# A change to a kernel

A Trainium2 kernel in Tile. Each change is traced through the code before it is run; then its result is given, and at the end why.

## The inputs

From the reference program:

~~~python
kernel_name = 'mk_adaln_d1_jaxref_r8_9aa6c8'
~~~

The reference program's inputs, by name, type and shape:

~~~text
L0_attn_u: float32 [4, 512, 256]
L0_attn_W_in: float32 [4640, 256]
L0_attn_conv_w: float32 [4352, 1, 4]
L0_attn_conv_b: float32 [4352]
L0_attn_z_bias: float32 [256]
L0_attn_D: float32 [32]
L0_attn_W_out: float32 [256, 256]
L0_ffn_W1: float32 [1024, 256]
L0_ffn_W2: float32 [256, 1024]
L0_ffn_W3: float32 [1024, 256]
L0_c: float32 [4, 256]
L0_wmod: float32 [256, 1536]
~~~

## The kernel

This version passes the check below.

~~~python
from contextlib import ExitStack
from heapq import heappop, heappush
from itertools import count
import ml_dtypes
import numpy as np
import concourse.bacc as bacc
import concourse.bass as bass
import concourse.tile as tile
from concourse import mybir
from concourse.bass_utils import run_bass_kernel_spmd
F32 = mybir.dt.float32
F32R = mybir.dt.float32r
BF16 = mybir.dt.bfloat16
AF = mybir.ActivationFunctionType
ALU = mybir.AluOpType
PSUM = bass.MemoryType.PSUM
DRAM = bass.MemoryType.DRAM
NB, S, DM = 4, 512, 256
NH, HD = 32, 8
Q = 64
NC = S // Q
HF = 1024
EPS = 1e-5
BF = ml_dtypes.bfloat16
def mamba_ffn(tc, ctx, u, c_t, wmod, win_t, cw, cb, zb, dsk, wo_t, w13_t, w2_t,
              k_ident, k_reset, k_dl, k_dr, k_had, k_own, out):
    nc = tc.nc
    ve, ac, gp, pe = nc.vector, nc.scalar, nc.gpsimd, nc.tensor
    E = ctx.enter_context
    NL = 6
    E(tc.manual_schedule(engines={mybir.EngineType.SP}))
    const = E(tc.tile_pool(name="const", bufs=1))
    wk = E(tc.tile_pool(name="wk", bufs=2))
    dram = E(tc.tile_pool(name="dram", bufs=1, space=DRAM))
    ps_p = E(tc.tile_pool(name="ps_p", bufs=3, space=PSUM))
    ps_m = E(tc.tile_pool(name="ps_m", bufs=3, space=PSUM))
    ps_1 = E(tc.tile_pool(name="ps_1", bufs=1, space=PSUM))
    agenda, now, ids = [], [0], count()
    def at_time(t, fn, *args):
        heappush(agenda, (t, next(ids), fn, args))
    def after(dt, fn, *args):
        at_time(now[0] + dt, fn, *args)
    def cload(src, shape, name, eng=nc.scalar):
        t = const.tile(shape, F32, name=name)
        eng.dma_start(t, src)
        return t
    def work(shape, name, tag, bufs=2, dtype=F32):
        return wk.tile(shape, dtype, name=name, tag=tag, bufs=bufs)
    def mtile(shape, name):
        return ps_m.tile(shape, F32, name=name, tag="m")
    def ptile(name):
        return ps_p.tile([128, S], F32, name=name, tag="p")
    def load_x(which, b, src, step=4):
        t = work([128, 4, DM], f"x{which}{b}", "x", 1)
        for n in range(0, 4, step):
            nc.sync.dma_start(t[:, n : n + step], src[:, n : n + step])
        return t
    def tok_rows(ap):
        return ap.rearrange("(t p) d -> p t d", p=128)
    x_in = {0: load_x(0, 0, tok_rows(u[0]), 2)}
    neghalf = const.tile([128, 4], F32, name="neghalf")
    gp.memset(neghalf, -0.5)
    warm = const.tile([128, 4], F32, name="warm")
    ac.activation(warm, neghalf, AF.Tanh)
    last = {}
    def behind(*engines):
        stack = ExitStack()
        for e in engines:
            stack.enter_context(tc.issue_after(last[e].ins))
        return stack
    idle = const.tile([128, S], BF16, name="idle")
    ve.memset(idle, 0.0)
    def keep_warm(n, ps):
        for _ in range(n):
            last[pe] = pe.matmul(ps, idle[:, :128], idle, start=True, stop=True)
    keep_warm(14, ptile("warm0"))
    c_sb = cload(c_t.rearrange("(k p) b -> p k b", p=128), [128, 2, NB], "c_sb")
    msc = const.tile([128, 8, NB], F32, name="msc")
    gdr = dram.tile([NB, 2, DM], F32, name="gdr")
    th = const.tile([128, 2, NB], F32, name="th")
    ac.activation(th, c_sb, AF.Tanh, scale=0.5)
    sc = const.tile([128, 2, NB], F32, name="sc")
    gp.tensor_tensor(sc, th, c_sb, ALU.mult)
    gp.tensor_tensor(sc, sc, c_sb, ALU.add)
    gp.tensor_scalar(sc, sc, 0.5, None, ALU.mult)
    def load_mod(grp, eng, *tag):
        t = wms[grp] = work([128, 2, DM], f"wm{grp}", *tag)
        eng.dma_start(t, wmod[:, DM * grp : DM * grp + DM].rearrange("(k p) c -> p k c", p=128))
        return t
    wms = {}
    for grp in (0, 1):
        load_mod(grp, nc.sync, "bt", 6)
    ident = cload(k_ident, [128, 128], "ident", nc.sync)
    def modulation(which):
        pm = mtile([128, 4, NB], f"pm{which}")
        for w in range(2):
            wm = wms[3 * which + w]
            for k in range(2):
                for kk in range(2):
                    pe.matmul(pm[:, 2 * w + k], wm[:, kk, 128 * k : 128 * k + 128], sc[:, kk],
                              start=(kk == 0), stop=(kk == 1))
        ve.tensor_copy(msc[:, 4 * which : 4 * which + 2], pm[:, 0:2])
        ve.tensor_scalar(msc[:, 4 * which + 2 : 4 * which + 4], pm[:, 2:4], 1.0, None, ALU.add)
    def gates():
        pg = mtile([128, 512], "pg")
        for n, grp in enumerate((2, 5)):
            wm = wms[grp]
            for kk in range(2):
                pe.matmul(pg[:NB, 256 * n : 256 * n + 256], sc[:, kk], wm[:, kk],
                          start=(kk == 0), stop=(kk == 1))
        gr = work([NB, 512], "gr", "l", NL)
        sg = work([NB, 512], "sg", "l", NL)
        ve.tensor_scalar(sg, pg[:NB], 0.0, 2.0, ALU.is_ge, ALU.mult)
        ac.activation(gr, pg[:NB], AF.Abs)
        ve.tensor_scalar(gr, gr, 0.25, None, ALU.max)
        ve.scalar_tensor_tensor(gr, sg, -1.0, gr, ALU.add, ALU.mult)
        after(2, nc.sync.dma_start, gdr, gr.rearrange("b (n d) -> b n d", n=2))
    modulation(0)
    def load_gate(which, b):
        t = work([128, DM], f"gate{which}{b}", "gate")
        nc.sync.dma_start(t, bass.AP(gdr.tensor, gdr.offset + (2 * b + which) * DM, [[0, 128], [1, DM]]))
        return t
    hzb = const.tile([128, 2], F32, name="hzb")
    xpad = const.tile([128, 2, NC, 4, 32], F32, name="xpad")
    sts = [const.tile([128, NC - 1, 4, 32], F32, name=f"sts{pp}") for pp in range(2)]
    xwz = const.tile([128, 4, 16, 2, 8], F32, name="xwz")
    for t in (xpad, *sts):
        gp.memset(t, 0.0)
    dls = [const.tile([94, 8, 128], BF16, name=f"dl{n}") for n in range(2)]
    drs = [const.tile([94, 4, S], BF16, name=f"dr{n}") for n in range(2)]
    kdl = const.tile([94, 128], BF16, name="kdl")
    kdr = const.tile([94, S], BF16, name="kdr")
    def spread_constants(n):
        ve.tensor_copy(dls[n], kdl.unsqueeze(1).to_broadcast([94, 8, 128]))
        ve.tensor_copy(drs[n][:88], kdr[:88].unsqueeze(1).to_broadcast([88, 4, S]))
    def fetch(src, c0, width, name, tag="stage", bufs=3):
        ts = []
        for k in range(2):
            t = work([128, width], f"{name}{k}_{c0}", tag, bufs)
            nc.sync.dma_start(t, src[128 * k : 128 * k + 128, c0 : c0 + width])
            ts.append(t)
        return ts
    def split(dst, c0, width, ts, e=ac):
        for k, t in enumerate(ts):
            d = dst[:, :, k, c0 : c0 + width]
            if e is ac:
                ac.activation(d[:, 0], t, AF.Copy)
            else:
                ve.tensor_copy(d[:, 0], t)
            gp.tensor_tensor(d[:, 1], t, d[:, 0].bitcast(F32), ALU.subtract)
    wa = const.tile([128, 2, 32], F32, name="wa")
    wxz = {}
    wo = const.tile([128, 2, 2, DM], F32R, name="wo")
    wq = {}
    def fetch_quad(n, half, **kw):
        return fetch(win_t[:, 544 + 1024 * n : 544 + 1024 * n + 1024], 512 * half, 512, f"wq{n}", **kw)
    def split_quad(n, half, ts, e=ac):
        if half == 0:
            wq[n] = work([128, 2, 2, 1024], f"wq{n}", "wq", 2, F32R)
        split(wq[n], 512 * half, 512, ts, e)
    def load_quad(n, half):
        split_quad(n, half, fetch_quad(n, half))
    def fetch_xz(i, **kw):
        return fetch(win_t[:, 256 * i : 256 * i + 256], 0, 256, f"wxz{i}", **kw)
    def split_xz(i, ts, e=ac):
        wxz[i] = work([128, 2, 2, 256], f"wxz{i}", "wxz", 1, F32R)
        split(wxz[i], 0, 256, ts, e)
    def load_wo():
        for k in range(2):
            st = work([128, 512], f"wo{k}", "stage", 3)
            nc.sync.dma_start(st[:, :DM], wo_t[128 * k : 128 * k + 128])
            ve.tensor_scalar(st[:, :DM], st[:, :DM], 0.5, None, ALU.mult)
            ve.tensor_copy(wo[:, 0, k], st[:, :DM])
            gp.tensor_tensor(wo[:, 1, k], st[:, :DM], wo[:, 0, k].bitcast(F32), ALU.subtract)
    w2d = dram.tile([128, 8, 2, DM], F32, name="w2d")
    w2s = {}
    def prepare_w2(cc):
        src, dst = [work([128, 8, 64], f"w2{v}{cc}", "stage", 3) for v in "ab"]
        nc.sync.dma_start(src, w2_t[cc])
        for h in (1, 2, 4):
            v = "p (x two h) d -> p two x h d"
            s_, d_ = src.rearrange(v, two=2, h=h), dst.rearrange(v, two=2, h=h)
            ve.tensor_tensor(d_[:, 0], s_[:, 0], s_[:, 1], ALU.add)
            gp.tensor_tensor(d_[:, 1], s_[:, 0], s_[:, 1], ALU.subtract)
            src, dst = dst, src
        w2s[cc] = src
    def finish_w2(cc):
        src = w2s.pop(cc)
        ph = mtile([128, 8, 64], f"hd{cc}")
        pe.matmul(ph, had, src, start=True, stop=True)
        hi, lo = [work([128, 8, 64], f"w2{v}{cc}", "stage", 3, F32R) for v in ("hi", "lo")]
        ac.activation(hi, ph, AF.Copy)
        ve.tensor_tensor(lo, ph, hi.bitcast(F32), ALU.subtract)
        for v, t in enumerate((hi, lo)):
            after(1, nc.sync.dma_start, w2d[:, :, v, 64 * cc : 64 * cc + 64], t.bitcast(F32))
    PASSES = ((0, 0), (0, 1), (1, 0))
    TERMS = [(0, 0, 0), (1, 0, 0), (0, 0, 1), (1, 0, 1), (0, 1, 0), (0, 1, 1)]
    def proj(ps, w, c0, ht):
        for n, (a, b, k) in enumerate(TERMS):
            last[pe] = pe.matmul(ps, w[:, a, k, c0 : c0 + 128], ht[k][:, b], start=(n == 0), stop=(n == 5))
    class Chain:
        def __init__(self):
            self.before = None
        def matmul(self, *args, **kw):
            with ExitStack() as order:
                if self.before is not None:
                    order.enter_context(tc.issue_after(self.before.ins))
                self.before = pe.matmul(*args, **kw)
    def normalize(b, which, x):
        mv = work([128, 4, 2], f"mv{which}{b}", "mv")
        rs = work([128, 4], f"rs{which}{b}", "rs")
        xn = work([128, 4, DM], f"xn{which}{b}", "xn", 1)
        for t in range(4):
            bs = work([128, 6], f"bs{which}{b}{t}", "bs")
            ve.bn_stats(bs, x[:, t])
            ve.bn_aggr(mv[:, t], bs)
        ve.tensor_scalar(rs, mv[:, :, 1], EPS, None, ALU.add)
        last[gp] = gp.tensor_tensor(rs, rs, neghalf, ALU.pow)
        if (b, which) == (0, 0):
            for t in range(4):
                ve.tensor_scalar(xn[:, t], x[:, t], mv[:, t, 0:1], rs[:, t : t + 1], ALU.subtract, ALU.mult)
            return xn
        nm = work([128, 4], f"nm{which}{b}", "nm")
        ve.scalar_tensor_tensor(nm, mv[:, :, 0], -1.0, rs, ALU.mult, ALU.mult)
        for t in range(4):
            ac.activation(xn[:, t], x[:, t], AF.Identity, bias=nm[:, t : t + 1], scale=rs[:, t : t + 1])
        return xn
    def modulate(b, which, xn):
        sh = [msc[:, 4 * which + k, b : b + 1] for k in range(2)]
        scl = [msc[:, 4 * which + 2 + k, b : b + 1] for k in range(2)]
        pts = [mtile([128, S], f"pt{which}{b}{k}") for k in range(2)]
        for t in range(4):
            for k in range(2):
                last[pe] = pe.transpose(pts[k][:, 128 * t : 128 * t + 128], xn[:, t, 128 * k : 128 * k + 128], ident)
        full = [work([128, S], f"hf{which}{b}{k}", "hf") for k in range(2)]
        hts = [work([128, 2, S], f"ht{which}{b}{k}", "ht", 6, F32R) for k in range(2)]
        ac.activation(hts[0][:, 0], pts[0], AF.Identity, bias=sh[0], scale=scl[0])
        for k in (1, 0):
            ve.tensor_scalar(full[k], pts[k], scl[k], sh[k], ALU.mult, ALU.add)
        last[ac] = ac.activation(hts[1][:, 0], pts[1], AF.Identity, bias=sh[1], scale=scl[1])
        e = ve if (which, b) == (0, 0) else gp
        for k in range(2):
            last[e] = e.tensor_tensor(hts[k][:, 1], full[k], hts[k][:, 0].bitcast(F32), ALU.subtract)
        return full, hts
    def spill(name, tiles):
        d = dram.tile([128, 2, 2, S], F32, name=name)
        for k in range(2):
            after(2, nc.sync.dma_start, d[:, k], tiles[k].bitcast(F32))
        return d
    def refill(name, d):
        ts = []
        for k in range(2):
            t = work([128, 2, S], f"{name}{k}", "ht", 6, F32R)
            nc.sync.dma_start(t.bitcast(F32), d[:, k])
            ts.append(t)
        return ts
    ht, htd, h2d, x2d, ygd = {}, {}, {}, {}, {}
    wdec, p_dr, p_dr3, p_end = {}, {}, {}, {}
    xns, fulls, phss, dfs = {}, {}, {}, {}
    def prologue(b, part, fill=None):
        if part == 0:
            if b not in x_in:
                x_in[b] = load_x(0, b, tok_rows(u[b]))
            with behind(*(["conv"] if b else [])):
                xns[b] = normalize(b, 0, x_in.pop(b))
        elif part == 1:
            fulls[b], ht[0, b] = modulate(b, 0, xns.pop(b))
            htd[b] = spill(f"htd{b}", ht[0, b])
        elif part == 2:
            full = fulls.pop(b)
            acc = mtile([128, 3, 128], f"pa{b}")
            pa, sums, rest = acc[:, 0], acc[:, 1], acc[:, 2]
            for k in range(2):
                for t in range(4):
                    last[pe] = pe.matmul(pa[32 * t : 32 * t + 32], wa[:, k], full[k][:, 128 * t : 128 * t + 128],
                              start=(k == 0), stop=(k == 1), skip_group_check=True, tile_position=(0, 32 * t))
            e = work([128, 128], f"spe{b}", "spe", 1)
            ac.activation(e, pa, AF.Abs)
            ac.activation(e, e, AF.Exp, scale=-1.0)
            last[ac] = ac.activation(e, e, AF.Ln, bias=1.0)
            if fill:
                fill()
            ve.scalar_tensor_tensor(pa, pa, 0.0, e, ALU.max, ALU.add)
            ve.tensor_tensor_scan(sums, reset, pa, 0.0, ALU.mult, ALU.subtract)
            parts = work([128, 3, 128], f"parts{b}", "parts", 1, BF16)
            ve.tensor_copy(parts[:, 0], sums)
            ve.tensor_tensor(rest, sums, parts[:, 0], ALU.subtract)
            ve.tensor_copy(parts[:, 1], rest)
            last[ve] = ve.tensor_tensor(parts[:, 2], rest, parts[:, 1], ALU.subtract)
            phs = phss[b] = work([128, 128], f"phs{b}", "phs", 1)
            ac.activation(phs, sums, AF.Copy)
            p_dr3[b] = dram.tile([NH, 3, S], BF16, name=f"p3{b}")
            p_dr[b] = dram.tile([NH, S], F32, name=f"pd{b}")
            p_end[b] = dram.tile([NH, NC], F32, name=f"pend{b}")
            nc.sync.dma_start(p_dr3[b].rearrange("h r (t l) -> t h r l", t=4), parts)
            after(1, write_sums, b, phs)
        elif part == 3:
            phs = phss.pop(b)
            df = dfs[b] = work([128, 128], f"df{b}", "df", 1)
            p_c = phs.rearrange("p (c l) -> p c l", l=Q)
            ve.tensor_tensor(df.rearrange("p (c l) -> p c l", l=Q), p_c[:, :, Q - 1 :].to_broadcast([128, 2, Q]),
                             p_c, ALU.subtract)
            ac.activation(df, df, AF.Exp)
        else:
            pw = mtile([128, 128], f"pw{b}")
            pe.transpose(pw, dfs.pop(b), ident)
            wdec[b] = const.tile([128, 4, 2, NH], F32, name=f"wd{b}")
            for q in range(2):
                ac.activation(wdec[b][:, :, q], pw.rearrange("p (t h) -> p t h", h=NH), AF.Copy,
                              scale=own[:, 0, 8 * q : 8 * q + 1])
    def write_sums(b, phs):
        nc.sync.dma_start(p_dr[b].rearrange("h (t l) -> t h l", t=4), phs)
        for t in range(4):
            nc.sync.dma_start(p_end[b][:, 2 * t : 2 * t + 2], phs[32 * t : 32 * t + 32, Q - 1 :: Q])
    def conv(ps, tl, dst):
        w = cw_sb[:, tl]
        ac.activation(dst, ps, AF.Identity, bias=cb_sb[:, tl : tl + 1], scale=w[:, 3:4])
        v = work([128, S], "cv", "cv", 3)
        last[ac] = ac.activation(v, ps, AF.Copy, scale=w[:, 0:1])
        ve.scalar_tensor_tensor(dst[:, 1:], ps[:, : S - 1], w[:, 2:3], dst[:, 1:], ALU.mult, ALU.add)
        last["conv"] = ve.scalar_tensor_tensor(dst[:, 2:], ps[:, : S - 2], w[:, 1:2], dst[:, 2:], ALU.mult, ALU.add)
        last[gp] = gp.tensor_tensor(dst[:, 3:], dst[:, 3:], v[:, : S - 3], ALU.add)
    units = [(i, b) for i in range(2) for b in range(NB)]
    NP = 64
    LOOK_P = 1
    AHEAD = 2
    T = dict(
        attend=0.12, turn_b=0.13, prep_l=-1.31, proj_b=-1.11, proj_c=-1, load_d=-3.13,
        states=-0.03, intra=0.1, turn=1.47, inter=2.53,
        x_proj=1.32, x0=-1.5, x1=2.12, x2=3.46, x3=3.77, gate_z=5.89, fin0=3.54, fin1=3.96, fin2=4.99, fin3=6.63,
        pro0=-11.83, pro1=-7.06, pro2=-4.93, pro3=-4.48, pro4=-3.88, next_ht=-3.77, pro04=0.27,
        quads=1.55, xz1=32.3, wo=19.68, mod=18.99, w2=40.89, wf0=56.74, wf1=62.02, wf2=62.29,
        load_w2=63.01, w2tag=1, w2gp=0, first_h2=59.14, lag=4.89, next_h2=-2.27,
    )
    def where(k):
        i, b = units[k // 8]
        return i, b, (k // 4) % 2, k % 4
    lts, bcs, ccs, bts, exs, des, xcs, xds, dcs, stt, pys, zts = ({} for _ in range(12))
    def load_d(m):
        n, pp = divmod(m, 2)
        i, b = units[n]
        t = p_dr3[b]
        if pp == 0:
            src = bass.AP(t.tensor, t.offset + 16 * i * 3 * S, [[Q, 3 * NC], [3 * S, 16], [1, Q]])
            nc.sync.dma_start(dls[n % 2][64:88], src)
        src = bass.AP(t.tensor, t.offset + (16 * i + 2 * pp) * 3 * S, [[S, 6], [12 * S, 4], [1, S]])
        nc.sync.dma_start(drs[pp][88:94], src)
    def prep_l(k):
        i, b, pp, g = where(k)
        pl = mtile([128, S], f"pl{k}")
        pe.matmul(pl, dls[k // 8 % 2][:, 2 * g + pp], drs[pp][:, g], start=True, stop=True)
        lts[k] = work([128, S], f"l{k}", "l", NL)
        ac.activation(lts[k], pl, AF.Exp)
    def project(k, half):
        i, b, pp, g = where(k)
        w = wq[2 * i + pp]
        tl = 2 + 8 * (2 * i + pp) + 2 * g
        dct, nm, nb = ((bcs, "bc", 3), (ccs, "cc", 8))[half]
        pb = ptile(f"p{nm}{k}")
        proj(pb, w, 256 * g + 128 * half, ht[i, b])
        dct[k] = work([128, S], f"{nm}{k}", nm, nb)
        conv(pb, tl + half, dct[k])
    def attend(k):
        ks = (k - 1, k)
        pgs = [mtile([128, S], f"pG{n}") for n in ks]
        chain = Chain()
        for c in range(NC):
            for n, pg in list(zip(ks, pgs))[::-1]:
                for j in range(2):
                    i, o = 64 * j, 64 * (j ^ (n % 2))
                    r, l = slice(i, i + 64), slice(Q * c, Q * c + Q)
                    chain.matmul(pg[o : o + 64, l], bcs[n][r, l], ccs[n][r, l], start=True, stop=True,
                                 tile_position=(i, o))
        for n, pg in zip(ks, pgs):
            ve.tensor_tensor(lts[n], pg, lts[n], ALU.mult)
    def turn_b(k):
        bc = bcs[k]
        pt = mtile([128, 4, 128], f"bT{k}")
        for t in range(4):
            pe.transpose(pt[:, t], bc[:, 128 * t : 128 * t + 128], ident)
        bts[k] = work([128, 4, 128], f"bt{k}", "bt", 6)
        ac.activation(bts[k], pt, AF.Copy)
    def x_fetch(n):
        i, b = units[n]
        exs[n] = work([128, S], f"ex{n}", "ex")
        nc.sync.dma_start(exs[n], bass.AP(p_dr[b].tensor, p_dr[b].offset + 16 * i * S, [[S, 16], [0, 8], [1, S]]))
        des[n] = work([128, 16, NC], f"de{n}", "de", 1)
        nc.sync.dma_start(des[n], bass.AP(p_end[b].tensor, p_end[b].offset + 16 * i * NC,
                                          [[0, 128], [NC, 16], [1, NC]]))
    def x_part1(n):
        with behind(ac):
            x_decays(n)
    def x_decays(n):
        ex = exs[n]
        ac.activation(ex, ex, AF.Exp)
        de = work([128, 16, NC], f"dx{n}", "dx", 1)
        ac.activation(de.rearrange("p (a g j) c -> p a g (j c)", a=2, g=4),
                      des.pop(n).rearrange("p (g a j) c -> p a g (j c)", a=2, g=4), AF.Exp)
        ac.activation(de[:, :, 0:1], de[:, :, 0:1], AF.Copy, scale=0.0)
        dc = dcs[n] = work([128, 16, HD, NC], f"dc{n}", "dc", 1)
        ac.activation(dc, de.unsqueeze(2).to_broadcast([128, 16, HD, NC]), AF.Copy)
    def x_proj(n):
        i, b = units[n]
        px = ptile(f"px{n}")
        proj(px, wxz[i], 0, ht[i, b])
        xcs[n] = work([128, S], f"xc{n}", "xc")
        conv(px, i, xcs[n])
    def x_part2(n):
        xds[n] = []
        for hf in range(2):
            xd = work([128, 4, 2, Q], f"xd{n}{hf}", "xd", 2)
            xch = xcs[n][:, 256 * hf : 256 * hf + 256].rearrange("p (c l) -> p c l", l=Q)
            ac.activation(xd, xch.unsqueeze(2).to_broadcast([128, 4, 2, Q]), AF.Copy)
            xds[n].append(xd)
    def x_part3(n):
        i, b = units[n]
        for hf, xd in enumerate(xds.pop(n)):
            pt = mtile([128, 4, 128], f"xt{n}{hf}")
            for c in range(4):
                pe.transpose(pt[:, c], xd[:, c].rearrange("p r l -> p (r l)"), ident)
            v = xpad[:, :, 4 * hf : 4 * hf + 4, :, :16].rearrange("p a c g x -> p a (c g) x")
            v = bass.AP(v.tensor, v.offset, [v.ap[0], [v.ap[1][0] + 16, 2], *v.ap[2:]])
            ve.tensor_tensor(v, pt.rearrange("p c (g a x) -> p a (c g) x", g=4, a=2),
                             own[:, 0].unsqueeze(1).unsqueeze(1).to_broadcast([128, 2, 16, 16]), ALU.mult)
            for t in range(2):
                ve.tensor_tensor(xwz[:, 2 * hf + t].rearrange("p h q x -> p q h x"),
                                 pt[:, 2 * t : 2 * t + 2].rearrange("p q (h x) -> p q h x", x=8),
                                 wdec[b][:, 2 * hf + t, :, 16 * i : 16 * i + 16]
                                 .unsqueeze(3).to_broadcast([128, 2, 16, 8]), ALU.mult)
    def states(m):
        pp = m % 2
        pst = mtile([128, 4, 128], f"ps{m}")
        for t in range(4):
            for g in range(4):
                pe.matmul(pst[32 * g : 32 * g + 32, t], xwz[:, t, 4 * g + 2 * pp : 4 * g + 2 * pp + 2].rearrange("p h q x -> p (h q x)"),
                          bts[4 * m + g][:, t], start=True, stop=True, tile_position=(0, 32 * g))
        for g in range(4):
            bts.pop(4 * m + g)
        stt[m] = work([128, 4, 128], f"st{m}", "st", 1)
        ac.activation(stt[m], pst, AF.Copy)
    def intra(m):
        n, pp = divmod(m, 2)
        if pp == 0:
            pys[n] = (ps_1.tile([128, S], F32, name=f"py{n}", tag="y"),
                      ps_1.tile([128, S], F32, name=f"pi{n}", tag="yi"))
        py = pys[n][0]
        for c in range(NC):
            for g in range(4):
                l = slice(Q * c, Q * c + Q)
                pe.matmul(py[32 * g : 32 * g + 32, l], xpad[:, pp, c, g], lts[4 * m + g][:, l],
                          start=(pp == 0 and c == 0), stop=(pp == 1), skip_group_check=True,
                          tile_position=(0, 32 * g))
        for g in range(4):
            lts.pop(4 * m + g)
    def turn_states(m):
        n, pp = divmod(m, 2)
        st = stt.pop(m)
        pt = mtile([128, 4, 16, NC], f"sT{m}")
        for t in range(4):
            pe.transpose(pt[:, :, :, 2 * t : 2 * t + 2].rearrange("p g (h x) q -> p (g h) q x", h=2), st[:, t], ident)
        sn = work([128, 4, 16, NC], f"sn{m}", "xd", 2)
        ve.tensor_tensor_scan(sn.rearrange("p g x c -> p (g x c)"),
                              dcs[n][:, 8 * pp : 8 * pp + 8].rearrange("p h x c -> p (h x c)"),
                              pt.rearrange("p g x c -> p (g x c)"), 0.0, ALU.mult, ALU.add)
        o = 16 * pp
        gp.tensor_tensor(sts[pp][:, :, :, o : o + 16].rearrange("p c g x -> p g x c"), sn[:, :, :, : NC - 1],
                         own.unsqueeze(3).to_broadcast([128, 4, 16, NC - 1]), ALU.mult)
    def inter(m):
        n, pp = divmod(m, 2)
        pi = pys[n][1]
        for c in range(1, NC):
            for g in range(4):
                l = slice(Q * c, Q * c + Q)
                pe.matmul(pi[32 * g : 32 * g + 32, l], sts[pp][:, c - 1, g], ccs[4 * m + g][:, l],
                          start=(pp == 0 and c == 1), stop=(pp == 1), skip_group_check=True,
                          tile_position=(0, 32 * g))
        for g in range(4):
            ccs.pop(4 * m + g)
    def gate_z(n):
        i, b = units[n]
        pz = ptile(f"pz{n}")
        proj(pz, wxz[i], 128, ht[i, b])
        zt = work([128, S], f"zt{n}", "zt", 1)
        zz = work([128, S], f"zz{n}", "zz", 1)
        ac.activation(zt, pz, AF.Tanh, bias=hzb[:, i : i + 1], scale=0.5)
        ac.activation(zz, pz, AF.Identity, bias=zb_sb[:, i : i + 1])
        ve.scalar_tensor_tensor(zt, zt, 1.0, zz, ALU.add, ALU.mult)
        zts[n] = zt
    def gate_y(n):
        i, b = units[n]
        ex, xc, zt = exs.pop(n), xcs.pop(n), zts.pop(n)
        py, pi = pys.pop(n)
        ve.tensor_tensor(ex[:, Q:], ex[:, Q:], pi[:, Q:], ALU.mult)
        ve.scalar_tensor_tensor(xc, xc, d_sb[:, i : i + 1], py, ALU.mult, ALU.add)
        gp.tensor_tensor(xc[:, Q:], xc[:, Q:], ex[:, Q:], ALU.add)
        gp.tensor_tensor(xc, xc, zt, ALU.mult)
        yg = work([128, 2, S], f"yg{n}", "yg", 1, F32R)
        ac.activation(yg[:, 0], xc, AF.Copy)
        gp.tensor_tensor(yg[:, 1], xc, yg[:, 0].bitcast(F32), ALU.subtract)
        return yg
    def out_project(b, ygs, ga, x):
        for t2 in range(2):
            po = mtile([128, 2, DM], f"po{b}{t2}")
            for t in range(2):
                tok = slice(128 * (2 * t2 + t), 128 * (2 * t2 + t) + 128)
                m = 0
                for k in range(2):
                    for a, w_ in PASSES:
                        pe.matmul(po[:, t], ygs[k][:, a, tok], wo[:, w_, k], start=(m == 0), stop=(m == 5))
                        m += 1
            tmp = work([128, 2, DM], f"ot{b}{t2}", "ot", 2)
            ve.tensor_tensor(tmp, po, ga.unsqueeze(1).to_broadcast([128, 2, DM]), ALU.mult)
            gp.tensor_tensor(x[:, 2 * t2 : 2 * t2 + 2], x[:, 2 * t2 : 2 * t2 + 2], tmp, ALU.add)
    ygt, gat = {}, {}
    def finish_unit(n, part):
        i, b = units[n]
        if part == 0:
            if i == 1:
                x_in[b] = load_x(1, b, tok_rows(u[b]))
                gat[b] = load_gate(0, b)
                ygt[0, b] = work([128, 2, S], f"yr{b}", "yr", 1, F32R)
                nc.sync.dma_start(ygt[0, b].bitcast(F32), ygd[b])
            ygt[i, b] = gate_y(n)
            if i == 0:
                ygd[b] = dram.tile([128, 2, S], F32, name=f"ygd{b}")
                after(2, nc.sync.dma_start, ygd[b], ygt.pop((0, b)).bitcast(F32))
        elif i == 1 and part == 1:
            out_project(b, [ygt.pop((k, b)) for k in range(2)], gat.pop(b), x_in[b])
            x2d[b] = dram.tile([128, 4, DM], F32, name=f"x2d{b}")
            after(1, nc.sync.dma_start, x2d[b], x_in[b])
        elif i == 1 and part == 2:
            xns[b] = normalize(b, 1, x_in.pop(b))
        elif i == 1 and part == 3:
            _, h2 = modulate(b, 1, xns.pop(b))
            h2d[b] = spill(f"h2d{b}", h2)
    wf = {}
    def load_ffn(h, *c0s):
        if 0 in c0s:
            wf[h] = work([128, 2, 2, 1024], f"wf{h}", "wq", 2, F32R)
        for c0 in c0s:
            split(wf[h], c0, 512, fetch(w13_t[:, 1024 * h : 1024 * h + 1024], c0, 512, f"wf{h}"))
    early = dict(tag="cc", bufs=8)
    q00 = fetch_quad(0, 0, **early)
    nc.sync.dma_start(wa, win_t[:, 512:544].rearrange("(k p) c -> p k c", p=128))
    cw_sb = cload(cw, [128, 34, 4], "cw_sb", nc.sync)
    cb_sb = cload(cb, [128, 34], "cb_sb", nc.sync)
    fxz = fetch_xz(0, **early)
    reset = cload(k_reset, [128, 128], "reset", nc.sync)
    q01 = fetch_quad(0, 1, **early)
    nc.sync.dma_start(kdl, k_dl)
    nc.sync.dma_start(kdr, k_dr)
    q10 = fetch_quad(1, 0, **early)
    zb_sb = cload(zb, [128, 2], "zb_sb", nc.sync)
    d_sb = cload(dsk, [128, 2], "d_sb", nc.sync)
    own = cload(k_own, [128, 4, 16], "own", nc.sync)
    q11 = fetch_quad(1, 1)
    had = cload(k_had, [128, 128], "had", nc.sync)
    prologue(0, 0)
    split_quad(0, 0, q00)
    prologue(0, 1)
    with behind(pe):
        keep_warm(8, ptile("warm1"))
    x_in[1] = load_x(0, 1, tok_rows(u[1]))
    def split_more():
        with behind(ve):
            split_xz(0, fxz, ve)
            spread_constants(0)
        with behind(ac):
            split_quad(0, 1, q01)
    prologue(0, 2, split_more)
    with behind(gp):
        gp.tensor_scalar(hzb, zb_sb, 0.5, None, ALU.mult)
    load_d(0)
    for k in range(AHEAD):
        for half in range(2):
            with behind(pe, ve):
                project(k, half)
        if k == 1:
            with behind(ac):
                split_quad(1, 0, q10)
    with behind(pe):
        x_proj(0)
    with behind(ac):
        split_quad(1, 1, q11)
    with behind(pe):
        keep_warm(10, ptile("warm2"))
    prologue(0, 3)
    with behind(pe):
        for k in range(LOOK_P):
            prep_l(k)
    h2 = {}
    w2h = []
    def ffn_up(b, f):
        w = wf[f // 4]
        p1, p3 = ptile(f"f1{b}{f}"), ptile(f"f3{b}{f}")
        proj(p1, w, 256 * (f % 4), h2[b])
        proj(p3, w, 256 * (f % 4) + 128, h2[b])
        t = work([128, S], f"ft{b}{f}", "bt", 6)
        ac.activation(t, p1, AF.Tanh, scale=0.5)
        ve.scalar_tensor_tensor(t, t, 1.0, p1, ALU.add, ALU.mult)
        ve.tensor_tensor(t, t, p3, ALU.mult)
        hi = work([128, S], f"fh{b}{f}", "cc", 8, F32R)
        lo = work([128, S], f"fl{b}{f}", "cc", 8, F32R)
        ac.activation(hi, t, AF.Copy)
        (ve if (b, f) == (NB - 1, 7) else gp).tensor_tensor(lo, t, hi.bitcast(F32), ALU.subtract)
        return hi, lo
    def ffn_down(b, f, hid, pds):
        for t in range(4):
            tok = slice(128 * t, 128 * t + 128)
            for m, (a, w_) in enumerate(PASSES):
                last[pe] = pe.matmul(pds[t // 2][:, t % 2], hid[a][:, tok], w2h[f][:, w_],
                          start=(f == 0 and t % 2 == 0 and m == 0), stop=(f == 7 and m == 2),
                          skip_group_check=True)
    def ffn_out(b, pds, gb, x2):
        w = 1 if b == NB - 1 else 2
        for t in range(0, 4, w):
            e = ve if b == NB - 1 and t >= 2 else gp
            o = work([128, 2, DM], f"fo{b}{t}", "ot", 2)
            pd = pds[t // 2][:, t % 2 : t % 2 + w]
            ve.tensor_tensor(o[:, :w], pd, gb.unsqueeze(1).to_broadcast([128, w, DM]), ALU.mult)
            e.tensor_tensor(x2[:, t : t + w], x2[:, t : t + w], o[:, :w], ALU.add)
            nc.sync.dma_start(tok_rows(out[b])[:, t : t + w], x2[:, t : t + w])
    hid, pds, x2, gb = {}, {}, {}, {}
    def up(s_):
        hid[s_] = ffn_up(s_ // 8, s_ % 8)
    def down(s_):
        b, f = divmod(s_, 8)
        if f == 0:
            pds[b] = [ps_1.tile([128, 2, DM], F32, name=f"pd{v}{b}", tag=v) for v in ("y", "yi")]
        ffn_down(b, f, hid.pop(s_), pds[b])
    def load_out(b):
        x2[b], gb[b] = load_x(2, b, x2d[b]), load_gate(1, b)
    def out_ffn(b):
        ffn_out(b, pds.pop(b), gb.pop(b), x2.pop(b))
    def load_w2():
        for f in range(8):
            t = work([128, 2, DM], f"w2h{f}", *(("w2h", 8) if T["w2tag"] else ("l", NL) if f < NL else ("bc", 3)), F32R)
            if T["w2gp"]:
                gp.dma_start(t, w2d[:, f])
            else:
                nc.sync.dma_start(t.bitcast(F32), w2d[:, f])
            w2h.append(t)
    def next_h2(b):
        h2[b] = refill(f"h2{b}", h2d[b])
    def next_ht(b):
        ht[1, b] = refill(f"hr{b}", htd[b])
    def next_mods(*grps):
        for grp in grps:
            load_mod(grp, nc.sync, "stage", 3)
    def preload(b):
        x_in[b] = load_x(0, b, tok_rows(u[b]))
    def xz1():
        split_xz(1, fetch_xz(1))
    for m in range(16):
        at_time(4 * m + 4 + T["states"], states, m)
        at_time(4 * m + 4 + T["intra"], intra, m)
        at_time(4 * m + 4 + T["turn"], turn_states, m)
        at_time(4 * m + 4 + T["inter"], inter, m)
        if m:
            at_time(4 * m + T["load_d"], load_d, m)
    for k in range(NP):
        if k % 2:
            at_time(k + T["attend"], attend, k)
        at_time(k + T["turn_b"], turn_b, k)
        if k >= AHEAD:
            at_time(k + T["proj_b"], project, k, 0)
            at_time(k + T["proj_c"], project, k, 1)
        if k >= LOOK_P:
            at_time(k + T["prep_l"], prep_l, k)
    for n, (i, b) in enumerate(units):
        if n:
            at_time(8 * n + T["x_proj"], x_proj, n)
        at_time(8 * n + T["x0"] if n else 1.2, x_fetch, n)
        if i == 0 and n > 1:
            at_time(8 * n + T["pro0"] - 2.5, preload, b)
        at_time(8 * n + T["x1"], x_part1, n)
        at_time(8 * n + T["x2"], x_part2, n)
        at_time(8 * n + T["x3"], x_part3, n)
        at_time(8 * n + T["gate_z"], gate_z, n)
        for part in range(4):
            at_time(8 * n + 8 + T[f"fin{part}"], finish_unit, n, part)
        if n and i == 0:
            for part in range(5):
                at_time(8 * n + T[f"pro{part}"], prologue, b, part)
        if i == 1:
            at_time(8 * n + T["next_ht"], next_ht, b)
    at_time(T["pro04"], prologue, 0, 4)
    def spread_second():
        with behind("conv"):
            spread_constants(1)
    at_time(0.3, spread_second)
    for (n, half), t in zip(((2, 0), (2, 1), (3, 0), (3, 1)), (27, 28, 31, 32)):
        at_time(t + T["quads"], load_quad, n, half)
    at_time(T["xz1"], xz1)
    at_time(T["wo"], load_wo)
    for n, grps in enumerate(((3, 4), (2, 5))):
        at_time(T["mod"] + 3 * n, next_mods, *grps)
        at_time(T["mod"] + 3 * n + 2, *((modulation, 1), (gates,))[n])
    for cc in range(4):
        at_time(T["w2"] + 5 * cc, prepare_w2, cc)
        at_time(T["w2"] + 5 * cc + 3, finish_w2, cc)
    at_time(T["wf0"], load_ffn, 0, 0)
    at_time(T["wf1"], load_ffn, 0, 512)
    at_time(T["wf2"], load_ffn, 1, 0, 512)
    at_time(T["load_w2"], load_w2)
    for s_ in range(8 * NB):
        at_time(NP + s_ + 0.8, up, s_)
        at_time(NP + s_ + T["lag"], down, s_)
    for b in range(NB):
        at_time(NP + 8 * b + T["lag"] + 4.1, load_out, b)
        at_time(NP + 8 * b + T["lag"] + 7.05, out_ffn, b)
        at_time(NP + 8 * b + T["next_h2"] if b else T["first_h2"], next_h2, b)
    while agenda:
        now[0], _, fn, args = heappop(agenda)
        fn(*args)
def _constants():
    p = np.arange(128)
    reset = np.tile((p % Q != 0).astype(np.float32), (128, 1))
    l, c = np.arange(S) % Q, np.arange(S) // Q
    dl = np.zeros((94, 128), BF)
    dl[:64] = np.arange(64)[:, None] == (p % Q)[None, :]
    dr = np.zeros((94, S), BF)
    dr[:64] = np.where(l[None, :] < np.arange(64)[:, None], -1e30, 0.0)
    for part in range(3):
        dr[64 + 8 * part : 72 + 8 * part] = -1.0 * (np.arange(NC)[:, None] == c[None, :])
        for j in range(2):
            dl[88 + 3 * j + part] = p // Q == j
    had = np.array([[1.0]])
    while had.shape[0] < 128:
        had = np.block([[had, had], [had, -had]])
    own = (p // 64)[:, None, None] ^ (np.arange(4) % 2)[None, :, None] == (np.arange(16) // 8)[None, None, :]
    return dict(k_own=own.astype(np.float32), k_ident=np.eye(128, dtype=np.float32), k_reset=reset, k_dl=dl, k_dr=dr,
                k_had=(had / 64.0).astype(np.float32))
def kernel(L0_attn_u, L0_attn_W_in, L0_attn_conv_w, L0_attn_conv_b, L0_attn_z_bias, L0_attn_D, L0_attn_W_out,
           L0_ffn_W1, L0_ffn_W2, L0_ffn_W3, L0_c, L0_wmod):
    A = lambda v: np.ascontiguousarray(np.asarray(v))
    w_in = np.asarray(L0_attn_W_in)
    order = []
    for i in range(2):
        for pp in range(2):
            for g in range(4):
                for base in (256, 2304):
                    h = 16 * i + 4 * g + 2 * pp
                    n = np.arange(128)
                    order.append(base + 64 * h + (n ^ 64 if g % 2 else n))
    order = np.concatenate(order)
    z = 4352
    rows = np.concatenate([np.arange(128), z + np.arange(128), 128 + np.arange(128), z + 128 + np.arange(128),
                           np.arange(4608, 4640), order])
    crow = np.concatenate([np.arange(256), order])
    chan = lambda v: A(v.reshape(-1, 128).T)
    arrays = dict(
        u=A(L0_attn_u),
        c_t=A(np.asarray(L0_c).T),
        wmod=A(L0_wmod),
        win_t=A(w_in[rows].T),
        cw=A(np.asarray(L0_attn_conv_w)[crow, 0].reshape(34, 128, 4).transpose(1, 0, 2)),
        cb=chan(np.asarray(L0_attn_conv_b)[crow]),
        zb=chan(np.asarray(L0_attn_z_bias)),
        dsk=chan(np.repeat(np.asarray(L0_attn_D), HD)),
        wo_t=A(np.asarray(L0_attn_W_out).T),
        w13_t=A(np.stack([np.asarray(w).reshape(8, 128, DM) for w in (L0_ffn_W1, L0_ffn_W3)], 1).reshape(2 * HF, DM).T),
        w2_t=A(np.asarray(L0_ffn_W2).reshape(4, 64, 8, 128).transpose(0, 3, 2, 1)),
        **_constants(),
    )
    nc = bacc.Bacc("TRN2", target_bir_lowering=False, num_devices=1)
    aps = {n: nc.dram_tensor(n, v.shape, BF16 if v.dtype == BF else F32, kind="ExternalInput").ap() for n, v in arrays.items()}
    out = nc.dram_tensor("out_y", (NB, S, DM), F32, kind="ExternalOutput").ap()
    with tile.TileContext(nc, schedule_with_timeline_sim=True, auto_bufs=True) as tc:
        with ExitStack() as ctx:
            mamba_ffn(tc, ctx, out=out, **aps)
    nc.finalize()
    r = run_bass_kernel_spmd(nc, [arrays], core_ids=[0])
    return r.results[0]["out_y"]
~~~

## The check

Each version is built for the chip and then run in the instruction-level simulator with its race detector on. The run must end, and the outputs must be finite and agree with the reference within bounds. A version can fail by a data race, a semaphore race, a deadlock, NaN or inf, wrong values, a read of memory that it has not written, or a refusal by the build. The simulator fills memory that was never written with NaN and refuses most reads of bytes that still belong to an earlier tile. Tile gives a tile its slot at its first write; tiles of one tag take their slots in the order in which the code first writes them, while other ready work may be reordered; a deadlock over slots is found when the kernel is built.

## Change 1, to the kernel above

~~~diff
--- before.py
+++ after.py
@@ -27,7 +27,7 @@
     nc = tc.nc
     ve, ac, gp, pe = nc.vector, nc.scalar, nc.gpsimd, nc.tensor
     E = ctx.enter_context
-    NL = 6
+    NL = 3
     E(tc.manual_schedule(engines={mybir.EngineType.SP}))
     const = E(tc.tile_pool(name="const", bufs=1))
     wk = E(tc.tile_pool(name="wk", bufs=2))
@@ -349,8 +349,9 @@
         i, b, pp, g = where(k)
         pl = mtile([128, S], f"pl{k}")
         pe.matmul(pl, dls[k // 8 % 2][:, 2 * g + pp], drs[pp][:, g], start=True, stop=True)
-        lts[k] = work([128, S], f"l{k}", "l", NL)
-        ac.activation(lts[k], pl, AF.Exp)
+        if k % 2 == 0:
+            lts[k // 2] = work([128, 2, S], f"l{k}", "l", NL)
+        ac.activation(lts[k // 2][:, k % 2], pl, AF.Exp)
     def project(k, half):
         i, b, pp, g = where(k)
         w = wq[2 * i + pp]
@@ -361,18 +362,19 @@
         dct[k] = work([128, S], f"{nm}{k}", nm, nb)
         conv(pb, tl + half, dct[k])
     def attend(k):
-        ks = (k - 1, k)
-        pgs = [mtile([128, S], f"pG{n}") for n in ks]
-        chain = Chain()
-        for c in range(NC):
-            for n, pg in list(zip(ks, pgs))[::-1]:
-                for j in range(2):
-                    i, o = 64 * j, 64 * (j ^ (n % 2))
-                    r, l = slice(i, i + 64), slice(Q * c, Q * c + Q)
-                    chain.matmul(pg[o : o + 64, l], bcs[n][r, l], ccs[n][r, l], start=True, stop=True,
-                                 tile_position=(i, o))
-        for n, pg in zip(ks, pgs):
-            ve.tensor_tensor(lts[n], pg, lts[n], ALU.mult)
+        lt = lts[k // 2]
+        for half in range(2):
+            pg = mtile([128, 2, S // 2], f"pG{k}{half}")
+            chain = Chain()
+            for c in range(NC // 2):
+                for n in (k, k - 1):
+                    for j in range(2):
+                        i, o = 64 * j, 64 * (j ^ (n % 2))
+                        l = Q * (NC // 2 * half + c)
+                        chain.matmul(pg[o : o + 64, n % 2, Q * c : Q * c + Q], bcs[n][i : i + 64, l : l + Q],
+                                     ccs[n][i : i + 64, l : l + Q], start=True, stop=True, tile_position=(i, o))
+            l = slice(S // 2 * half, S // 2 * half + S // 2)
+            ve.tensor_tensor(lt[:, :, l], pg, lt[:, :, l], ALU.mult)
     def turn_b(k):
         bc = bcs[k]
         pt = mtile([128, 4, 128], f"bT{k}")
@@ -447,11 +449,11 @@
         for c in range(NC):
             for g in range(4):
                 l = slice(Q * c, Q * c + Q)
-                pe.matmul(py[32 * g : 32 * g + 32, l], xpad[:, pp, c, g], lts[4 * m + g][:, l],
+                pe.matmul(py[32 * g : 32 * g + 32, l], xpad[:, pp, c, g], lts[2 * m + g // 2][:, g % 2, l],
                           start=(pp == 0 and c == 0), stop=(pp == 1), skip_group_check=True,
                           tile_position=(0, 32 * g))
-        for g in range(4):
-            lts.pop(4 * m + g)
+        for g in range(2):
+            lts.pop(2 * m + g)
     def turn_states(m):
         n, pp = divmod(m, 2)
         st = stt.pop(m)
~~~

### Trace

1. The diff in order.
- `NL = 6` becomes `NL = 3`: slot count of tag "l" in pool wk, which `gr` and `sg` in `gates` also use.
- `prep_l`: one tile `[128, 2, S]` per pair k//2, allocated at even k; the Exp writes half `k % 2`.
- `attend`: two PSUM tiles `[128, S]`, one per n, become two tiles `[128, 2, S // 2]`, one per half of the sequence, each holding both n. There is a new `Chain` per half and one multiply per half.
- `intra`: reads `lts[2 * m + g // 2][:, g % 2, l]` and pops two pairs instead of four tiles.

2. Space. Tag "l" was 6 × 512 × 4 = 12288 bytes per partition, and is now 3 × 1024 × 4 = 12288. `gr` and `sg` (2048 bytes each) fit a 4096-byte slot. `load_w2` with `w2tag=1` takes tag "w2h", so its `NL` branch is dead. The new pG tile is 2 × 256 × 4 = 2048 bytes, exactly one bank, of the three "m" slots.

3. Indices of the pairs. k=0 writes pair 0 half 0; k=1 writes pair 0 half 1. `attend(1)` takes `lts[0]`, and `pg[.., n % 2, ..]` puts n=1 in half 1 and n=0 in half 0, matching. `intra(0)` with g=0..3 reads pairs 0,0,1,1 at halves 0,1,0,1. For m=5, g=2: pair 11 half 0, which is k=22 = 4·5+2. Last, m=15, g=3: pair 31 half 1, k=63. All agree. `prep_l(k)` runs at k−1.31 and `attend(k)` at k+0.12, so both halves are written before the multiply.

4. Columns in `attend`. half=1, c=3: l = 64·(4+3) = 448, so the operands read 448:512 and the output columns are 192:256 of that n. The multiply covers `lt[:, :, 256:512]`. Every column of pg is written in both halves of the partitions: n even gives o = 0, 64 and n odd gives o = 64, 0. No unwritten PSUM is read. The multiply has one PSUM input and one SBUF input with equal shapes [128,2,256], which is legal on VectorE.

5. Slots of tag "l": do three pairs suffice? Pair p is first written at 2p−1.31; `intra(m)`, at 4m+4.1, releases 2m and 2m+1. Pair 2m+2 comes at 4m+2.69 and pair 2m+3 at 4m+4.69. So before `intra(m)` exactly three are live, and the next request comes after the release in code order.

6. `gates` runs at 18.99+5 = 23.99. Pairs 10, 11 and 12 (12 came at 22.69) hold all three slots, and `intra(5)`, which releases 10 and 11, is at 24.1, later in the code. Is this a cycle? `sg` and `gr` wait for `intra(5)`. `intra(5)` needs the products of `attend(21)` and `attend(23)` (23.12), xpad from `x_part3(2)` (19.77), and py of unit 2, already held. None touches `sg`, `gr` or an "m" tile allocated after `pg`. Only SP is scheduled by hand, so PE work that is ready may pass the waiting writes. `intra(5)` runs, and two slots come free.

7. Afterwards pair 13 (24.69) needs one slot: `sg` ends with the `scalar_tensor_tensor` of `gates`. Pair 14 (26.69) needs another: `gr` ends with the gdr DMA queued at 25.99, ahead of it in code. Before that DMA on SP stands `load_d(7)` at 24.87, which waits on reads of `drs[1]` by `prep_l(20..23)`, all earlier. No cycle is seen.

8. PSUM banks in `attend`, old form. For k=1 the order per c was n=1: (i,o) = (0,64), (64,0) into one bank; n=0: (0,0), (64,64) into another. In the first bank, partitions 64–127 were written only by row tile 0 and partitions 0–63 only by row tile 64; in the second, the reverse. Each bank × quadrant therefore had one row tile.

9. New form, k=1, half=0, c=0, all into the single bank of pG10:
- n=1, j=0: rows 0–63, partitions 64–127, columns 256:320.
- n=1, j=1: rows 64–127, partitions 0–63, columns 256:320.
- n=0, j=0: rows 0–63, partitions 0–63, columns 0:64.
- n=0, j=1: rows 64–127, partitions 64–127, columns 0:64.
The second and third are different row tiles writing partitions 0–63 of the same bank, back to back. The first and fourth do the same on 64–127.

10. Does anything order them? `chain.matmul` adds `tc.issue_after(self.before.ins)`, an edge on the same engine without a semaphore, so it fixes issue order only. Tile likewise gives two TensorE instructions queue order only, which does not suffice across row tiles. The Trainium skill's page on PSUM states that different row tiles cannot access the same bank at the same time, that software must synchronise them, and that such writes into one bank × quadrant were measured to raise the collision error, at 4 or more fp32 columns per matmul. The width here is 64. The page on TensorE states that matmuls on distinct row groups start about 4 ns apart and run concurrently, so the overlap is the normal case. Disjoint columns do not help, since the conflict goes by bank and quadrant.

11. `start=True` on each matmul clears status bits over the shared bank × quadrant, but each matmul is its own group with `stop=True` and nothing accumulates in pG. Later clears do not touch the data, so this yields no wrong sum.

12. Weighing. Indices, shapes, space and the slot order of "l" hold, with `gates` the tightest place and free of a cycle. What remains is the merged pG bank: writes from row tiles 0 and 64 into the same quadrants, ordered by issue alone, from `attend(1)` onward and on every later pair. The forecast is a PSUM bank conflict between TensorE writes, reported as a data race; the doubt is whether the check follows conflicts between two instructions of one engine.

Verdict before the run: it fails with a data race (chance of passing: 23 in 100).

### Result

The version failed with a data race.

~~~text
PsumBankConflict: PSUM bank conflict (core 0): PE WRITE(pG10_473) and the earlier PE WRITE(pG10_473) both use PSUM bank 5, partitions 0-31, and nothing orders them: the earlier instruction is PE instruction #157 and engine PE is only synchronized with PE instructions through #141. PSUM collision: two Tensor Engine matmuls from different row tiles (stationary operands at SBUF partitions 64 and 0, tiling mode 64x64) write the same PSUM bank quadrant (partitions 0-63 and 0-63) without ordering. The PE array runs different row tiles of one tiling mode concurrently; on trn2 this is NRT error 1004 (PSUM_COLLISION) at 4 or more fp32 columns per matmul and silently wrong sums at 1-2 columns.
Prior Instruction I-475 :  PE Matmult out=[dt.float32@pG10_473_set+256:[[512, 64], [1, 64]]] in=[dt.float32@cc1_326_set+32768:[[512, 64], [1, 64]], dt.float32@bc1_312_set+32768:[[512, 64], [1, 64]]] start_tensor_calc=True stop_tensor_calc=True tile_size=(64, 64) tile_position=(64, 0) 
Current Instruction I-476 :  PE Matmult out=[dt.float32@pG10_473_set:[[512, 64], [1, 64]]] in=[dt.float32@cc0_298_set:[[512, 64], [1, 64]], dt.float32@bc0_284_set:[[512, 64], [1, 64]]] start_tensor_calc=True stop_tensor_calc=True tile_size=(64, 64) tile_position=(0, 0) 
~~~

## Trying a fix

Steps 9 and 10 found it: I-475 and I-476 are step 9's second and third matmuls, row tiles 64 and 0 into `pG10_473`, bank 5; #157 lies beyond #141. Dropping the odd-group flip, also in `order` and `own`, gives each quadrant one row tile and keeps the halved pair tiles.

~~~diff
--- before.py
+++ after.py
@@ -370,5 +370,5 @@
                 for n in (k, k - 1):
                     for j in range(2):
-                        i, o = 64 * j, 64 * (j ^ (n % 2))
+                        i = o = 64 * j
                         l = Q * (NC // 2 * half + c)
                         chain.matmul(pg[o : o + 64, n % 2, Q * c : Q * c + Q], bcs[n][i : i + 64, l : l + Q],
@@ -731,5 +731,5 @@
     while had.shape[0] < 128:
         had = np.block([[had, had], [had, -had]])
-    own = (p // 64)[:, None, None] ^ (np.arange(4) % 2)[None, :, None] == (np.arange(16) // 8)[None, None, :]
+    own = np.tile((p // 64)[:, None, None] == (np.arange(16) // 8)[None, None, :], (1, 4, 1))
     return dict(k_own=own.astype(np.float32), k_ident=np.eye(128, dtype=np.float32), k_reset=reset, k_dl=dl, k_dr=dr,
                 k_had=(had / 64.0).astype(np.float32))
@@ -745,5 +745,5 @@
                     h = 16 * i + 4 * g + 2 * pp
                     n = np.arange(128)
-                    order.append(base + 64 * h + (n ^ 64 if g % 2 else n))
+                    order.append(base + 64 * h + n)
     order = np.concatenate(order)
     z = 4352
~~~

Rows 0-63 now write only partitions 0-63 and rows 64-127 only 64-127, for both parities. `order` feeds weights and convolution alike, `own` keeps shape [128, 4, 16] and its index 0, and `prep_l` and `xpad` already use unflipped heads, so values should agree. No tile or slot count changes. What remains is a slot deadlock near `gates`, or another fault that the early stop hid; both look less likely than a pass. Chance of passing: 85 in 100.

The patched version passed the check.

The run confirms that the patch cures the conflict and that the reordered heads still give right values in the simulator; the patched version was not run on a chip. The slot deadlock that the forecast still allowed was already ruled out: such a deadlock is found at the build, the failing version was built and reached the simulator, and the patch changes no tile or slot count. No wait is added, and the change stands whole. Given up is the odd groups' use of positions (0, 64) and (64, 0). One PSUM tile per n would also serve.

## Why change 1 failed

The Trainium skill's PSUM page decides it: two row tiles may not write one bank × quadrant at once, and software must order them. Before the change the flip was harmless, because each n had its own bank. A chip would meet the fault too: the page gives a measured error 1004 at 4 or more fp32 columns, and here there are 64. The failing version on a chip is not run.

The trace in hindsight. Steps 8 to 10 decided it, and they hold: the old banks were safe, the merged one is not, and the chain does not order its writers. The first result settles the doubt in step 12: the check does follow conflicts between two instructions on PE. The failing version was built, so the build had already found no deadlock over slots, as steps 5 to 7 say; its run stopped too early to test the values that steps 3, 4 and 11 concern. The patched version keeps the pair tiles, `NL = 3` and the place of `gates`, and it passed, which bears out the indices, the slot order of tag "l" and the absence of a cycle.

When a change merges two matmul outputs into one PSUM tile, list `tile_position` and output partitions for every matmul into that bank; two row tiles of one tiling mode in one bank quadrant need a real wait or an explicit drain, neither of which `tc.issue_after` gives, or separate banks, or a layout that leaves each quadrant of the bank one row tile.
